# A change to a kernel

A Trainium2 kernel in Tile for eight cores. Each change is traced through the code before it is run; then its result is given, and at the end why.

## The inputs

From the reference program:

~~~python
kernel_name = 'mk_decoder_postln_d1_seqx_r4_0e3bf9'
~~~

The reference program's inputs, by name, type and shape, before any split over the cores:

~~~text
x: bfloat16 [8, 112, 512]
ctx_512: bfloat16 [8, 375, 128]
L0_attn_wq_down: bfloat16 [384, 512]
L0_attn_wq_up: bfloat16 [2048, 384]
L0_attn_wq_rope: bfloat16 [1024, 384]
L0_attn_q_norm_w: bfloat16 [384]
L0_attn_wkv_down: bfloat16 [128, 512]
L0_attn_kv_norm_w: bfloat16 [128]
L0_attn_wkv_up: bfloat16 [4096, 128]
L0_attn_wk_rope: bfloat16 [64, 512]
L0_attn_wo: bfloat16 [512, 2048]
L0_xattn_Wq: bfloat16 [512, 512]
L0_xattn_Wkv_expand: bfloat16 [1024, 128]
L0_xattn_Wout: bfloat16 [512, 512]
L0_ffn_gate_w: bfloat16 [512, 16]
L0_ffn_gate_b: bfloat16 [16]
L0_ffn_ew1: bfloat16 [16, 512, 128]
L0_ffn_eb1: bfloat16 [16, 128]
L0_ffn_ew2: bfloat16 [16, 128, 512]
L0_ffn_eb2: bfloat16 [16, 512]
L0_ffn_sw1: bfloat16 [2, 512, 2048]
L0_ffn_sb1: bfloat16 [2, 2048]
L0_ffn_sw2: bfloat16 [2, 2048, 512]
L0_ffn_sb2: bfloat16 [2, 512]
~~~

## The kernel

This version passes the check below. Parts that the changes do not touch are left out, as marked.

~~~python
import contextlib
import math
import ml_dtypes
import numpy as np
import concourse.bass as bass
import concourse.tile as tile
from concourse import mybir
from concourse.libnrt import PhysicalAddress, get_dma_mask_from_physical, logical_to_physical_core_id
BF = mybir.dt.bfloat16
F16 = mybir.dt.float16
F32 = mybir.dt.float32
ACT = mybir.ActivationFunctionType
ALU = mybir.AluOpType
AX = mybir.AxisListType
POOL = mybir.EngineType.Pool
T = 112
D = 512
# ... lines 18 to 20 left out
ARMS = 512
# ... lines 22 to 51 left out
        for two in range(2):
# ... lines 53 to 59 left out
def _peers(arm):
    base = arm.logical - arm.logical % 8
    out = []
    for r in range(8):
        pa = PhysicalAddress.from_phys(logical_to_physical_core_id(base + r, arm.node_id_4, trn_type="TRN2"))
        out.append((pa, get_dma_mask_from_physical(arm.pa.phys, pa.phys)))
    return out
def kernel(tc, ins, outs):
    nc = tc.nc
    out = outs[0]
    I = {k.replace("L0_", ""): v for k, v in ins.items()}
    V, S, P, G = nc.vector, nc.scalar, nc.tensor, nc.gpsimd
# ... lines 72 to 74 left out
    with contextlib.ExitStack() as st:
        pool = st.enter_context(tc.tile_pool(name="sb", bufs=1))
        wk = st.enter_context(tc.tile_pool(name="wk", bufs=2))
        pmm = st.enter_context(tc.tile_pool(name="pmm", bufs=4, space=bass.MemoryType.PSUM))
        ptp = st.enter_context(tc.tile_pool(name="ptp", bufs=2, space=bass.MemoryType.PSUM))
        pac = st.enter_context(tc.tile_pool(name="pac", bufs=1, space=bass.MemoryType.PSUM))
        def sb(shape, name, dt=BF):
            return pool.tile(shape, dt, name=name)
        def mm_t():
            return pmm.tile([128, 512], F32, name="mmp", tag="mm")
        def tp_t(dt=BF):
            return ptp.tile([128, 512 if dt == F32 else 1024], dt, name="tpp", tag="tp")
        def tm_t():
            return pmm.tile([128, 1024], BF, name="mmb", tag="mm")
        def acc_t(tag):
            return pac.tile([128, 512], F32, name="acc" + tag, tag="acc" + tag)
        S.preload_act_table_set("natural_log_exp_and_others")
        every = [sb([T, 4, D], f"every{h}") for h in range(2)]
        st.enter_context(tc.manual_schedule(engines=MANUAL))
# ... lines 94 to 96 left out
        wqd = sb([128, 3, 512], "wqd")
        wkd = sb([128, 2, 512], "wkd")
        nwb = sb([T, 512], "nwb")
        ctx = sb([T, 128], "ctx")
        gw = sb([128, 4, 16], "gw")
        gb = sb([T, 16], "gb")
        bia = sb([24, 128], "bia")
        b2 = sb([18, 512], "b2")
        sw1 = [sb([128, 4, 1024], f"sw1_{q}") for q in range(2)]
        sw2 = [sb([128, 8, 512], f"sw2_{q}") for q in range(2)]
        ew1 = sb([128, 8, 512], "ew1")
        ew2 = sb([128, 8, 512], "ew2")
        wkvu = sb([128, 8, 128], "wkvu")
        wqr = sb([128, 2, 384], "wqr")
        wos = sb([128, 4, 512], "wos")
        xwq = sb([128, 4, 128], "xwq")
        xwo = sb([128, 4, 128], "xwo")
        xwkv = sb([128, 2, 128], "xwkv")
        mineC = sb([128, 1280], "mineC", F16)
        scr = sb([1, 2], "scr", F16)
        wqu = sw2[1][:].rearrange("p a b -> p (a b)")[:, 0:1536].rearrange("p (k c) -> p k c", k=4)
        def load_ffn():
            nc.sync.dma_start(scr[:], agC[0:1, 0, 0:2])
            for q in range(2):
                src = I["ffn_sw1"][0, :, q * 1024 : (q + 1) * 1024].rearrange("(p k) h -> p k h", k=4)
                nc.sync.dma_start(sw1[q][:], src)
            for q in range(2):
                src = I["ffn_sw2"][0, q * 1024 : (q + 1) * 1024, :].rearrange("(j p) d -> p j d", p=128)
                nc.sync.dma_start(sw2[q][:], src)
            nc.sync.dma_start(ew1[:], I["ffn_ew1"].rearrange("e (p k) h -> p e (k h)", k=4))
            nc.sync.dma_start(ew2[:], I["ffn_ew2"].rearrange("e p d -> p e d"))
        wrv = I["attn_wk_rope"].rearrange("(i two) c -> two i c", two=2)
# ... lines 129 to 160 stand in the diff
        sinT = rope[:, T : 2 * T]
        cosN = rope[0:T, 2 * T : 2 * T + 32]
        sinN = rope[0:T, 2 * T + 32 : 2 * T + 96]
        warm = wk.tile([128, 512], BF, name="warm", bufs=1)
        V.memset(warm[:], 0.0)
        tp = tp_t(F32)
# ... lines 167 to 173 stand in the diff
            return t
        eps6 = const("eps6", 1e-6)
        eps5 = const("eps5", 1e-5)
        euler = const("euler", math.e)
        lsc = const("lsc", -0.5 * math.log(192.0))
# ... lines 179 to 184 left out
        id16 = sb([128, 128], "id16", F16)
        V.tensor_copy(id16[:], ident)
        a1 = [sb([128, 2, 3, 192], f"a1_{i}", F16) for i in range(4)]
        a2 = [sb([128, 2048], f"a2_{i}", F16) for i in range(4)]
        bo = [sb([128, 2048], f"bo_{i}", F16) for i in range(4)]
        agC = sb([128, 4, 1280], "agC", F16)
        x3 = sb([T, D], "x3")
# ... lines 192 to 194 left out
        a1f = [t[:].rearrange("p c ch f -> p (c ch f)") for t in a1]
# ... lines 196 to 199 left out
        def out_w(s):
            return bo[s][:]
        with tc.collective(
            replica_groups=[list(range(8))],
            shared_outs=[t[:] for t in (*a1[1:], *a2[1:], *bo[1:], agC, x2m, cx, ypm, *every)],
            sems=18,
        ) as cc:
            def piece(arm, src, dst, flip, k):
                pa = _peers(arm)[arm.logical % 8 ^ flip][0]
                return ([src], [bass.Dst(dst, rid=pa.rid, pnc=pa.pnc, write_sem=cc.sems[k].sem)])
            def send(*pieces):
                cc.remote_dma_fused(
                    [bass.RemoteDMATransfer(dma_engine_mask=0xFFFF, pieces=list(pieces), alu_op=bass.HOSTGEN_ALU_COPY)]
                )
            def exchange():
                for arm in tc.SwitchCoreId([POOL], n=ARMS):
                    me = arm.logical % 8
                    def both(src, dsts, k):
                        send(piece(arm, src, dsts[2], 2, k), piece(arm, src, dsts[1], 1, k + 1))
                    def forward(buf, k, j):
                        cc.wait_inc(cc.sems[k], 16, acquire=[buf[2][:]], block_collective=True)
                        flat = [t[:].rearrange("p a b c -> p (a b c)") if len(t.shape) == 4 else t[:] for t in buf[2:]]
                        send(piece(arm, flat[0], flat[1], 1, j))
                    both(a1f[0], a1f, 0)
                    both(a2[0][:], [t[:] for t in a2], 3)
                    forward(a1, 0, 2)
                    forward(a2, 3, 5)
                    both(bo[0][:], [t[:] for t in bo], 6)
                    mine, over = agC[:, me % 4, :], agC[:, (me ^ 2) % 4, :]
                    send(piece(arm, mineC[:], mine, 2, 9), piece(arm, mineC[:], mine, 1, 10), piece(arm, mineC[:], mine, 0, 10))
                    forward(bo, 6, 8)
                    cc.wait_inc(cc.sems[9], 16, acquire=[agC[:]], block_collective=True)
                    send(piece(arm, over, over, 1, 11))
                for i, buf in enumerate((a1, a2, bo)):
                    cc.wait_inc(cc.sems[3 * i + 1], 16, acquire=[buf[1][:]])
                    cc.wait_inc(cc.sems[3 * i + 2], 16, acquire=[buf[3][:]])
                cc.wait_inc(cc.sems[10], 32, acquire=[agC[:]])
                cc.wait_inc(cc.sems[11], 16, acquire=[agC[:]])
            tp = tp_t()
            for k in range(4):
                P.transpose(tp[:, k * T : (k + 1) * T], xs[:, k * 128 : (k + 1) * 128], ident[0:T, 0:T])
            xT = sb([128, 4, T], "xT")
            V.tensor_copy(xT[:].rearrange("p k t -> p (k t)"), tp[:, 0 : 4 * T])
# ... lines 243 to 256 stand in the diff
                P.matmul(ps2[0:T, 0:64], xT[:, k, :], wdT[:, k, 512:576], start=(k == 0), stop=(k == 3))
            tpr = tm_t()
            for i in range(6):
                P.transpose(tpr[:, i * 128 : (i + 1) * 128], wqr[:, i // 3, (i % 3) * 128 : (i % 3 + 1) * 128], ident)
            tv = tpr[:, 0:768].rearrange("p (i f) -> p i f", i=6)
            av = a1[0][:].rearrange("p c ch f -> p (c ch) f")
            junk = sb([T, 512], "junk")
            ss = sb([T, 2], "ss", F32)
            S.activation(junk[:, 0:384], ps[0:T, 0:384], ACT.Square, scale=1.0 / math.sqrt(384.0), accum_out=ss[:, 0:1])
            S.activation(junk[:, 384:512], ps[0:T, 384:512], ACT.Square, scale=1.0 / math.sqrt(128.0), accum_out=ss[:, 1:2])
            V.tensor_copy(av[:, :, 0:128], tv)
            V.tensor_copy(av[:, :, 128:192], tv[:, :, 0:64])
            lg = sb([T, 2], "lg", F32)
            S.activation(lg[:], ss[:], ACT.Ln, bias=eps6[0:T, :])
# ... lines 271 to 282 stand in the diff
            V.scalar_tensor_tensor(kvn[:], ps[0:T, 384:512], rst[:, 1:2], nwb[:, 384:512], ALU.mult, ALU.mult)
# ... lines 284 to 297 stand in the diff
                V.tensor_sub(krr[:, 2 + h, :, h, :], k1[:], krr[:, h, :, h, :])
            maskb = mask.unsqueeze(1).broadcast_to([T, 4, T])
            qaT = sb([128, 16, T], "qaT", F16)
            qhi = sb([128, 8, T], "qhi", F16)
            qlo = sb([128, 8, T], "qlo", F16)
            vv = sb([T, 16, 128], "vv", F16)
            y = acc_t("0")
            tiles = {}
            def f2(ap):
                return ap.rearrange("p a b -> p (a b)")
            def vproj(g):
                ps = mm_t()
                P.matmul(ps[0:T, :], kvcT[:], abs_w(g)[:, 1536:2048], start=True, stop=True)
                (S.copy if g % 2 else V.tensor_copy)(f2(vv[:, 4 * g : 4 * g + 4, :]), ps[0:T, :])
            def q_rope_mm(g):
                ps = mm_t()
                for sw in range(2):
                    for c in range(2):
                        for ch in range(3):
                            P.matmul(
                                ps[:, (2 * sw + c) * T : (2 * sw + c + 1) * T],
                                rope_w(g)[:, c, ch, 64 * sw : 64 * sw + 128],
                                qcT[:, ch, :],
                                start=(ch == 0),
                                stop=(ch == 2),
                            )
                tiles["qr", g] = ps
            def q_rope(g):
                ps = tiles["qr", g]
                t1 = wk.tile([128, 2, T], F32, name="t1")
                t2 = wk.tile([128, 2, T], F32, name="t2")
                V.tensor_mul(t1[:], ps[:, 0 : 2 * T].rearrange("p (c t) -> p c t", c=2), cosT.unsqueeze(1).broadcast_to([128, 2, T]))
                V.tensor_mul(
                    t2[:], ps[:, 2 * T : 4 * T].rearrange("p (c t) -> p c t", c=2), sinT.unsqueeze(1).broadcast_to([128, 2, T])
                )
                V.tensor_add(f2(t1[:]), f2(t1[:]), f2(t2[:]))
                S.copy(f2(qhi[:, 2 * g : 2 * g + 2, :]), f2(t1[:]))
                tiles["t1", g] = t1
            def q_low(g):
                V.tensor_sub(f2(qlo[:, 2 * g : 2 * g + 2, :]), f2(tiles["t1", g][:]), f2(qhi[:, 2 * g : 2 * g + 2, :]))
            def q_abs(g):
                ps = mm_t()
                for j in range(4):
                    for ch in range(3):
                        P.matmul(
                            ps[:, j * T : (j + 1) * T],
                            abs_w(g)[:, ch * 512 + j * 128 : ch * 512 + (j + 1) * 128],
                            qcT[:, ch, :],
                            start=(ch == 0),
                            stop=(ch == 2),
                        )
                S.copy(f2(qaT[:, 4 * g : 4 * g + 4, :]), ps[:, 0 : 4 * T])
            def scores(g):
                ps = mm_t()
                P.matmul(ps[0:T, 0 : 4 * T], ident[0:T, 0:T], maskb, start=True, stop=False)
                for v in range(2):
                    for c in range(2):
                        o = ps[0:T, 2 * c * T : 2 * (c + 1) * T]
                        P.matmul(o, qhi[:, 2 * g + c, :], kpad[:, 2 * v : 2 * v + 2, :], start=False, stop=False)
                for j in range(4):
                    P.matmul(ps[0:T, j * T : (j + 1) * T], qaT[:, 4 * g + j, :], kvcT[:], start=False, stop=False)
                for c in range(2):
# ... lines 360 to 415 stand in the diff
                    for j in range(4):
                        P.transpose(
                            tp[:, hh * 512 + j * 128 : hh * 512 + (j + 1) * 128],
                            wos[:, j, (2 * hf + hh) * 128 : (2 * hf + hh + 1) * 128],
                            ident,
# ... lines 421 to 465 stand in the diff
                for c in range(4):
                    P.matmul(
                        ps[:, c * T : (c + 1) * T],
                        agC[:, c // 2, 1024 + (c % 2) * 128 : 1152 + (c % 2) * 128],
                        ctxT[:],
# ... lines 471 to 532 stand in the diff
            x1T = sb([128, 4, T], "x1T", F16)
            V.tensor_copy(f2(x1T[:]), tp[:, 0 : 4 * T])
            V.tensor_sub(hl1[:, 1, :], x32[:], hl1[:, 0, :])
            qpT = sb([128, 4, T], "qpT", F16)
            busy(idle, 1)
            ps = acc_t("1")
            for c in range(4):
                for k in range(4):
                    P.matmul(
                        ps[:, c * T : (c + 1) * T],
                        agC[:, c, k * 128 : (k + 1) * 128],
                        x1T[:, k, :],
# ... lines 545 to 551 stand in the diff
            for c in range(4):
# ... lines 553 to 566 stand in the diff
                    sh[:],
                    sx[j][0:T, 0 : 4 * T].rearrange("p (j k) -> p j k", j=4),
                    nmx[j][:].unsqueeze(2).broadcast_to([T, 4, T]),
                )
                return sh
            def x_exp(j, sh):
                p = wk.tile([T, 4, T], F16, name=f"px{j}", bufs=1)
                if sh is not None:
                    S.activation(f2(p[:]), f2(sh[:]), ACT.Exp)
# ... lines 576 to 582 stand in the diff
                    P.transpose(tp[0:T, c * T : (c + 1) * T], px[j][:, c, :], id16[0:T, 0:T])
                pT = wk.tile([T, 4, T], F16, name=f"pTx{j}", bufs=1)
                copy(f2(pT[:]), tp[0:T, 0 : 4 * T])
                pTx[j] = pT
            def x_pv(j):
                for c in range(4):
                    h = 4 * c + j
                    P.matmul(po[c // 2][:, h % 8, :], pTx[j][:, c, :], v33[:, h, :], start=True, stop=True)
# ... lines 591 to 624 stand in the diff
                    P.transpose(
                        tp[:, i * T : (i + 1) * T], xon[:, 4 * c : 4 * c + 4, :].rearrange("p h d -> p (h d)"), id16[0:T, 0:T]
                    )
                tps.append(tp)
# ... lines 629 to 637 stand in the diff
            def x2_transposes(e):
                tp = tp_t(F16)
# ... lines 640 to 646 stand in the diff
                send(piece(arm, f2(x2T[:, 0:4, :]), f2(x2m[:]), 1, 12))
            cc.wait_inc(cc.sems[12], 16, acquire=[x2m[:]])
            units = [(0, 0), (0, 4), (0, 8)] + [(1, c) for c in range(0, 24, 4)] + [(0, 12), (0, 16), (0, 20)]
            ys = {}
            hps = {}
            hTs = {}
            def w1(u):
                who, first = units[u]
# ... lines 655 to 662 left out
            def gelu(u):
                who, first = units[u]
                hT = wk.tile([128, 4, T], BF, name="hT", bufs=4)
                for j in range(4):
                    n = first + j
                    S.activation(hT[:, j, :], hps[u][:, j * T : (j + 1) * T], ACT.Gelu, bias=b1[:, n : n + 1])
                if first >= 16:
                    hg = wk.tile([128, 4, T], BF, name="hG", bufs=4)
# ... lines 671 to 688 stand in the diff
            w1(1)
            ps = tp_t(F32)
            for k in range(8):
                P.matmul(ps[0:T, 0:16], x2T[:, k, :], gw[:, k % 4, :], start=(k == 0), stop=(k == 7))
            gelu(0)
            gl = sb([T, 16], "gl", F32)
            V.tensor_add(gl[:], ps[0:T, 0:16], gb[:])
# ... lines 696 to 698 left out
            V.tensor_scalar(ga[:], gl[:], top[:, 0:1], None, ALU.subtract)
            ge = sb([T, 16], "ge", F32)
            G.tensor_tensor(ge[:], euler[0:T, :].broadcast_to([T, 16]), ga[:], ALU.pow)
# ... lines 702 to 709 stand in the diff
            V.tensor_reduce(gs[:], ge[:], AX.X, ALU.add)
            gr = sb([T, 1], "gr", F32)
            V.reciprocal(gr[:], gs[:])
            gm = sb([T, 16], "gm", F32)
            V.tensor_scalar(gm[:], gl[:], top[:, 1:2], gr[:], ALU.is_ge, ALU.mult)
# ... lines 715 to 731 left out
            def combine():
# ... lines 733 to 736 left out
                for arm in tc.SwitchCoreId([POOL], n=ARMS):
                    h = arm.logical % 2
                    send(
                        piece(arm, cT[8 * (1 - h) : 8 * (1 - h) + 8, :], cx[:, 1, :], 1, 13),
                        piece(arm, cT[8 * h : 8 * h + 8, :], cx[:, 0, :], 0, 13),
                    )
# ... lines 743 to 749 stand in the diff
                    bcast(2 * u - 13)
                w1(u)
                gelu(u - 1)
                w2(u - 2)
                if u == 10:
                    half = sb([T, D], "half", F16)
                    V.tensor_copy(half[:], ys[1][0:T, :])
                    for arm in tc.SwitchCoreId([POOL], n=ARMS):
                        send(piece(arm, half[:], ypm[:], 1, 14))
                    cc.wait_inc(cc.sems[14], 16, acquire=[ypm[:]])
            gelu(11)
# ... lines 761 to 769 stand in the diff
                cc.remote_dma_fused(
                    [
                        bass.RemoteDMATransfer(
                            dma_engine_mask=m,
                            srcs=[x3[:]],
                            dsts=[bass.Dst(every[me // 4][:, me % 4, :], rid=pa.rid, pnc=pa.pnc, write_sem=cc.sems[16 + me // 4].sem)],
# ... lines 776 to 779 left out
                if me == 0:
                    for half, inc in ((0, 64), (1, 32)):
                        cc.wait_inc(cc.sems[16 + half], inc, acquire=[every[half][:]])
                        nc.sync.dma_start(out[4 * half : 4 * half + 4].rearrange("r t d -> t r d"), every[half][:])
~~~

## The check

Each version is built for the chip and then run in the instruction-level simulator with its race detector on. The run must end, and the outputs must be finite and agree with the reference within bounds. A version can fail by a data race, a semaphore race, a deadlock, NaN or inf, wrong values, a read of memory that it has not written, or a refusal by the build. The simulator fills memory that was never written with NaN and refuses most reads of bytes that still belong to an earlier tile. Tile gives a tile its slot at its first write; tiles of one tag take their slots in the order in which the code first writes them, while other ready work may be reordered; a deadlock over slots is found when the kernel is built.

## Change 1, to the kernel above

~~~diff
--- before.py
+++ after.py
@@ -129,32 +129,32 @@
         wqv = I["attn_wq_rope"].rearrange("(h hi two) c -> two hi h c", h=2, two=2)
         nc.sync.dma_start(con[:, 0:128], cdram[:, 0:128])
         nc.scalar.dma_start(xs[:], I["x"][0, :, :])
-        nc.sync.dma_start(wkd[:, 0, :], I["attn_wkv_down"][:, :])
-        nc.scalar.dma_start(wkd[0:32, 1, :], wrv[0])
-        nc.sync.dma_start(wqd[:, 0, :], I["attn_wq_down"][0:128, :])
+        nc.sync.dma_start(wqd[:], I["attn_wq_down"].rearrange("(j p) d -> p j d", p=128))
+        nc.scalar.dma_start(wkd[:, 0, :], I["attn_wkv_down"][:, :])
+        nc.sync.dma_start(wkd[0:32, 1, :], wrv[0])
         nc.scalar.dma_start(wkd[32:64, 1, :], wrv[1])
-        for j in range(1, 3):
-            nc.sync.dma_start(wqd[:, j, :], I["attn_wq_down"][128 * j : 128 * j + 128, :])
         for e in range(2):
             nc.sync.dma_start(wqr[64 * e : 64 * e + 64], wqv[e])
+        nc.sync.dma_start(wkvu[:], I["attn_wkv_up"].rearrange("(h p) c -> p h c", p=128))
+        nc.sync.dma_start(nwb[:, 0:384], I["attn_q_norm_w"].rearrange("(o e) -> o e", o=1).broadcast_to([T, 384]))
+        nc.sync.dma_start(nwb[:, 384:512], I["attn_kv_norm_w"].rearrange("(o e) -> o e", o=1).broadcast_to([T, 128]))
         nc.sync.dma_start(rope[0:T, 2 * T :], rdram[0:T, 2 * T :])
         nc.sync.dma_start(wqu, I["attn_wq_up"].rearrange("(h p) c -> p h c", p=128))
-        nc.sync.dma_start(nwb[:, 0:384], I["attn_q_norm_w"].rearrange("(o e) -> o e", o=1).broadcast_to([T, 384]))
-        nc.sync.dma_start(nwb[:, 384:512], I["attn_kv_norm_w"].rearrange("(o e) -> o e", o=1).broadcast_to([T, 128]))
-        nc.sync.dma_start(wkvu[:], I["attn_wkv_up"].rearrange("(h p) c -> p h c", p=128))
         nc.sync.dma_start(rope[:, 0 : 2 * T], rdram[:, 0 : 2 * T])
         nc.sync.dma_start(con[0:T, 128:240], cdram[0:T, 128:240])
-        nc.sync.dma_start(wos[:], I["attn_wo"].rearrange("(j p) c -> p j c", p=128))
-        nc.sync.dma_start(xwq[:], I["xattn_Wq"].rearrange("p (k c) -> p k c", k=4))
-        nc.sync.dma_start(xwkv[:], I["xattn_Wkv_expand"].rearrange("(k p) c -> p k c", p=128))
-        nc.sync.dma_start(xwo[:], I["xattn_Wout"].rearrange("(k p) c -> p k c", p=128))
-        nc.sync.dma_start(ctx[:], I["ctx_512"][0, 0:T, :])
-        nc.sync.dma_start(bia[0:16, :], I["ffn_sb1"].rearrange("s (j p) -> (s j) p", p=128))
-        nc.sync.dma_start(bia[16:24, :], I["ffn_eb1"][:, :])
-        nc.sync.dma_start(gw[:], I["ffn_gate_w"].rearrange("(p k) e -> p k e", k=4))
-        nc.sync.dma_start(gb[:], I["ffn_gate_b"].rearrange("(o e) -> o e", o=1).broadcast_to([T, 16]))
-        nc.sync.dma_start(b2[0:16, :], I["ffn_eb2"][:, :])
-        nc.sync.dma_start(b2[16:18, :], I["ffn_sb2"][:, :])
+        def load_wo():
+            nc.sync.dma_start(wos[:], I["attn_wo"].rearrange("(j p) c -> p j c", p=128))
+        def load_small():
+            nc.sync.dma_start(xwq[:], I["xattn_Wq"].rearrange("p (k c) -> p k c", k=4))
+            nc.sync.dma_start(xwkv[:], I["xattn_Wkv_expand"].rearrange("(k p) c -> p k c", p=128))
+            nc.sync.dma_start(xwo[:], I["xattn_Wout"].rearrange("(k p) c -> p k c", p=128))
+            nc.sync.dma_start(ctx[:], I["ctx_512"][0, 0:T, :])
+            nc.sync.dma_start(bia[0:16, :], I["ffn_sb1"].rearrange("s (j p) -> (s j) p", p=128))
+            nc.sync.dma_start(bia[16:24, :], I["ffn_eb1"][:, :])
+            nc.sync.dma_start(gw[:], I["ffn_gate_w"].rearrange("(p k) e -> p k e", k=4))
+            nc.sync.dma_start(gb[:], I["ffn_gate_b"].rearrange("(o e) -> o e", o=1).broadcast_to([T, 16]))
+            nc.sync.dma_start(b2[0:16, :], I["ffn_eb2"][:, :])
+            nc.sync.dma_start(b2[16:18, :], I["ffn_sb2"][:, :])
         ident = con[:, 0:128]
         mask = con[0:T, 128:240]
         cosT = rope[:, 0:T]
@@ -167,7 +167,7 @@
         def busy(out, n):
             for _ in range(n):
                 P.matmul(out[:, 0:512], warm[:, 0:128], warm[:], start=True, stop=True)
-        busy(tp, 8)
+        busy(tp, 7)
         def const(name, val):
             t = sb([128, 1], name, F32)
             V.memset(t[:], val)
@@ -243,14 +243,14 @@
             wdT = sb([128, 4, 576], "wdT")
             ps = acc_t("0")
             ps2 = acc_t("1")
-            for j in (3, 4, 0, 1, 2):
+            for j in (0, 1, 2, 3, 4):
                 tp = tm_t() if j < 3 else tp_t()
                 n = 64 if j == 4 else 128
                 for k in range(4):
                     src = wqd[:, j, k * 128 : (k + 1) * 128] if j < 3 else wkd[0:n, j - 3, k * 128 : (k + 1) * 128]
                     P.transpose(tp[:, k * 128 : k * 128 + n], src, ident[0:n, 0:n])
                 tv = tp[:, 0:512].rearrange("p (k n) -> p k n", k=4)
-                (S.copy if j in (3, 0) else V.tensor_copy)(wdT[:, :, j * 128 : j * 128 + n], tv[:, :, 0:n])
+                (S.copy if j in (0, 3) else V.tensor_copy)(wdT[:, :, j * 128 : j * 128 + n], tv[:, :, 0:n])
             for k in range(4):
                 P.matmul(ps[0:T, :], xT[:, k, :], wdT[:, k, 0:512], start=(k == 0), stop=(k == 3))
             for k in range(4):
@@ -271,12 +271,6 @@
             rst = sb([T, 2], "rst", F32)
             S.activation(rst[:, 0:1], lg[:, 0:1], ACT.Exp, scale=-0.5, bias=lsc[0:T, :])
             S.activation(rst[:, 1:2], lg[:, 1:2], ACT.Exp, scale=-0.5)
-            k1 = sb([T, 2, 32], "k1", F32)
-            k2 = sb([T, 2, 32], "k2", F32)
-            V.tensor_mul(k1[:], ps2[0:T, 0:64].rearrange("p (two i) -> p two i", two=2), cosN.unsqueeze(1).broadcast_to([T, 2, 32]))
-            V.tensor_mul(k2[:, 0, :], ps2[0:T, 32:64], sinN[:, 0:32])
-            V.tensor_mul(k2[:, 1, :], ps2[0:T, 0:32], sinN[:, 32:64])
-            V.tensor_add(k1[:], k1[:], k2[:])
             qn = sb([T, 384], "qn", F16)
             kvn = sb([T, 128], "kvn", F16)
             V.scalar_tensor_tensor(qn[:], ps[0:T, 0:384], rst[:, 0:1], nwb[:, 0:384], ALU.mult, ALU.mult)
@@ -284,14 +278,32 @@
             qcT = sb([128, 3, T], "qcT", F16)
             kvcT = sb([128, T], "kvcT", F16)
             kpad = sb([128, 4, T], "kpad", F16)
-            busy(acc_t("1"), 4)
+            def absorb(ch, copy):
+                pa = mm_t() if ch < 3 else tm_t()
+                for hh in range(4):
+                    o = pa[:, hh * 128 : hh * 128 + 128]
+                    if ch < 3:
+                        P.matmul(o, wqu[:, hh, ch * 128 : (ch + 1) * 128], wkvu[:, 2 * hh, :], start=True, stop=True)
+                    else:
+                        P.transpose(o, wkvu[:, 2 * hh + 1, :], ident)
+                copy(a2[0][:, ch * 512 : (ch + 1) * 512], pa[:, 0:512])
+            busy(acc_t("1"), 2)
+            absorb(3, S.copy)
             tp = tp_t(F16)
             for j in range(3):
                 P.transpose(tp[:, j * T : (j + 1) * T], qn[:, j * 128 : (j + 1) * 128], id16[0:T, 0:T])
             P.transpose(tp[:, 3 * T : 4 * T], kvn[:], id16[0:T, 0:T])
-            busy(acc_t("1"), 2)
             V.tensor_copy(qcT[:].rearrange("p k t -> p (k t)"), tp[:, 0 : 3 * T])
             S.copy(kvcT[:], tp[:, 3 * T : 4 * T])
+            absorb(0, S.copy)
+            k1 = sb([T, 2, 32], "k1", F32)
+            k2 = sb([T, 2, 32], "k2", F32)
+            V.tensor_mul(k1[:], ps2[0:T, 0:64].rearrange("p (two i) -> p two i", two=2), cosN.unsqueeze(1).broadcast_to([T, 2, 32]))
+            V.tensor_mul(k2[:, 0, :], ps2[0:T, 32:64], sinN[:, 0:32])
+            V.tensor_mul(k2[:, 1, :], ps2[0:T, 0:32], sinN[:, 32:64])
+            V.tensor_add(k1[:], k1[:], k2[:])
+            absorb(1, V.tensor_copy)
+            absorb(2, S.copy)
             for h in range(2):
                 V.tensor_copy(krr[:, h, :, h, :], k1[:])
             for h in range(2):
@@ -360,56 +372,67 @@
                     o = ps[0:T, 2 * c * T : 2 * (c + 1) * T]
                     P.matmul(o, qlo[:, 2 * g + c, :], kpad[:, 0:2, :], start=False, stop=(c == 1))
                 tiles["s", g] = ps
-            def row_max(g):
-                nm = wk.tile([T, 4], F32, name="nm")
+            def part(kind, g, js, shape, dt):
+                if js[0] == 0:
+                    tiles[kind, g] = wk.tile(shape, dt, name=kind)
+                return tiles[kind, g]
+            ALL4 = (0, 1, 2, 3)
+            def row_max(g, js=ALL4):
+                nm = part("nm", g, js, [T, 4], F32)
+                a, n = js[0], len(js)
                 V.tensor_reduce(
-                    nm[:], tiles["s", g][0:T, 0 : 4 * T].rearrange("p (j k) -> p j k", j=4), AX.X, ALU.max, negate=True
+                    nm[:, a : a + n],
+                    tiles["s", g][0:T, a * T : (a + n) * T].rearrange("p (j k) -> p j k", j=n),
+                    AX.X,
+                    ALU.max,
+                    negate=True,
                 )
-                tiles["nm", g] = nm
-            def exps(g):
+            def exps(g, js=ALL4):
                 ps, nm = tiles["s", g], tiles["nm", g]
-                p = wk.tile([T, 4, T], F16, name="p")
-                z = wk.tile([T, 4], F32, name="z")
-                for j in range(4):
+                p = part("p", g, js, [T, 4, T], F16)
+                z = part("z", g, js, [T, 4], F32)
+                for j in js:
                     S.activation(
                         p[:, j, :], ps[0:T, j * T : (j + 1) * T], ACT.Exp, bias=nm[:, j : j + 1], accum_out=z[:, j : j + 1]
                     )
-                tiles["p", g] = (p, z)
-            def normalise(g):
-                p, z = tiles["p", g]
-                rz = wk.tile([T, 4], F32, name="rz")
-                V.reciprocal(rz[:], z[:])
-                pn = wk.tile([T, 4, T], F16, name="pn")
-                for j in range(4):
+            def normalise(g, js=ALL4):
+                p, z = tiles["p", g], tiles["z", g]
+                rz = part("rz", g, js, [T, 4], F32)
+                pn = part("pn", g, js, [T, 4, T], F16)
+                a, n = js[0], len(js)
+                V.reciprocal(rz[:, a : a + n], z[:, a : a + n])
+                for j in js:
                     V.tensor_scalar_mul(pn[:, j, :], p[:, j, :], rz[:, j : j + 1])
-                tiles["pn", g] = pn
-            def transp(g):
+            def transp(g, js=ALL4, copy=V.tensor_copy):
                 tp = tp_t(F16)
-                for j in range(4):
+                a, n = js[0], len(js)
+                for j in js:
                     P.transpose(tp[0:T, j * T : (j + 1) * T], tiles["pn", g][:, j, :], id16[0:T, 0:T])
-                pT = wk.tile([T, 4, T], F16, name="pT")
-                V.tensor_copy(f2(pT[:]), tp[0:T, 0 : 4 * T])
-                tiles["pT", g] = pT
-            def pv(g):
+                pT = part("pT", g, js, [T, 4, T], F16)
+                copy(f2(pT[:, a : a + n, :]), tp[0:T, a * T : (a + n) * T])
+            def pv(g, js=ALL4, copy=S.copy):
                 pT = tiles["pT", g]
-                po = acc_t("1")
-                for j in range(4):
+                if js[0] == 0:
+                    tiles["po", g] = acc_t("1")
+                po = tiles["po", g]
+                a, n = js[0], len(js)
+                for j in js:
                     P.matmul(po[:, j * T : (j + 1) * T], vv[:, 4 * g + j, :], pT[:, j, :], start=True, stop=True)
-                oT = wk.tile([128, 4, T], F16, name="oT")
-                S.copy(f2(oT[:]), po[:, 0 : 4 * T])
-                tiles["o", g] = oT
-            def oproj(g):
+                oT = part("oT", g, js, [128, 4, T], F16)
+                copy(f2(oT[:, a : a + n, :]), po[:, a * T : (a + n) * T])
+            def oproj(g, js=ALL4, halves=1):
                 if g == 0:
                     P.matmul(y[0:T, :], ident[0:T, 0:T], xs[:], start=True, stop=False)
-                for j in range(4):
-                    h = 4 * g + j
-                    P.matmul(
-                        y[0:T, :],
-                        tiles["o", g][:, j, :],
-                        out_w(g)[:, j * 512 : (j + 1) * 512],
-                        start=False,
-                        stop=(h == 15),
-                    )
+                w = 512 // halves
+                for h in range(halves):
+                    for j in js:
+                        P.matmul(
+                            y[0:T, h * w : (h + 1) * w],
+                            tiles["oT", g][:, j, :],
+                            out_w(g)[:, j * 512 + h * w : j * 512 + (h + 1) * w],
+                            start=False,
+                            stop=(g == 3 and j == 3),
+                        )
             def out_cols(hf):
                 tp = tm_t()
                 for hh in range(2):
@@ -421,45 +444,39 @@
                         )
                 (S.copy if hf else V.tensor_copy)(bo[0][:, hf * 1024 : (hf + 1) * 1024], tp[:])
             q_rope_mm(0)
+            q_rope(0)
+            nc.sync.dma_start(scr[:], qcT[0:1, 0, 0:2])
+            load_wo()
             tp = tp_t(F16)
             for v in range(4):
                 P.transpose(tp[:, v * T : (v + 1) * T], krr[:, v].rearrange("p a b c -> p (a b c)"), id16[0:T, 0:T])
             S.copy(kpad[:].rearrange("p k t -> p (k t)"), tp[:, 0 : 4 * T])
-            q_rope(0)
-            for ch in range(4):
-                pa = mm_t() if ch < 3 else tm_t()
-                for hh in range(4):
-                    o = pa[:, hh * 128 : hh * 128 + 128]
-                    if ch < 3:
-                        P.matmul(o, wqu[:, hh, ch * 128 : (ch + 1) * 128], wkvu[:, 2 * hh, :], start=True, stop=True)
-                    else:
-                        P.transpose(o, wkvu[:, 2 * hh + 1, :], ident)
-                (S.copy if ch % 2 else V.tensor_copy)(a2[0][:, ch * 512 : (ch + 1) * 512], pa[:, 0:512])
             q_abs(0)
-            out_cols(0)
+            nc.sync.dma_start(scr[:], qaT[0:1, 0, 0:2])
+            load_small()
             q_low(0)
             scores(0)
             row_max(0)
-            out_cols(1)
             exps(0)
             vproj(0)
-            tp = tm_t()
-            for k in range(4):
-                P.transpose(tp[:, k * 128 : (k + 1) * 128], xwq[:, k, :], ident)
-                P.transpose(tp[:, 512 + k * 128 : 640 + k * 128], xwo[:, k, :], ident)
-            V.tensor_copy(mineC[:, 0:1024], tp[:])
-            tp = tp_t()
-            for k in range(2):
-                P.transpose(tp[:, k * 128 : (k + 1) * 128], xwkv[:, k, :], ident)
-            P.transpose(tp[:, 256 : 256 + T], ctx[:], ident[0:T, 0:T])
-            P.transpose(tp[:, 384:408], bia[:], ident[0:24, 0:24])
-            S.copy(mineC[:, 1024:1280], tp[:, 0:256])
+            out_cols(0)
+            out_cols(1)
+            def late_prep():
+                tp = tm_t()
+                for k in range(4):
+                    P.transpose(tp[:, k * 128 : (k + 1) * 128], xwq[:, k, :], ident)
+                    P.transpose(tp[:, 512 + k * 128 : 640 + k * 128], xwo[:, k, :], ident)
+                V.tensor_copy(mineC[:, 0:1024], tp[:])
+                tp = tp_t()
+                for k in range(2):
+                    P.transpose(tp[:, k * 128 : (k + 1) * 128], xwkv[:, k, :], ident)
+                P.transpose(tp[:, 256 : 256 + T], ctx[:], ident[0:T, 0:T])
+                P.transpose(tp[:, 384:408], bia[:], ident[0:24, 0:24])
+                S.copy(mineC[:, 1024:1280], tp[:, 0:256])
+                S.copy(ctxT[:], tp[:, 256 : 256 + T])
+                V.tensor_copy(b1[:], tp[:, 384:408])
             ctxT = sb([128, T], "ctxT")
-            S.copy(ctxT[:], tp[:, 256 : 256 + T])
             b1 = sb([128, 24], "b1", F32)
-            V.tensor_copy(b1[:], tp[:, 384:408])
-            exchange()
-            load_ffn()
             xkT = sb([128, 4, T], "xkT", F16)
             def xkeys():
                 ps = mm_t()
@@ -471,62 +488,86 @@
                         start=True,
                         stop=True,
                     )
-                S.copy(f2(xkT[:]), ps[:, 0 : 4 * T])
+                S.activation(f2(xkT[:]), ps[:, 0 : 4 * T], ACT.Copy, scale=1.0 / math.sqrt(32.0))
             def xvals():
                 ps = mm_t()
                 P.matmul(ps[0:T, :], ctxT[:], agC[:, 2:4, 1024:1280], start=True, stop=True)
                 V.tensor_copy(v33[:, :, 0:32], ps[0:T, :].rearrange("p (h d) -> p h d", h=16))
-            for g in range(4):
-                if g > 0:
-                    scores(g)
-                    row_max(g)
-                    transp(g - 1)
-                    exps(g)
-                if g < 3:
-                    q_rope_mm(g + 1)
-                    q_rope(g + 1)
+            q_rope_mm(1)
+            q_rope(1)
+            late_prep()
+            exchange()
+            load_ffn()
+            q_low(1)
+            normalise(0)
+            q_abs(1)
+            vproj(1)
+            for g in range(1, 3):
+                scores(g)
+                row_max(g)
+                transp(g - 1)
+                exps(g)
+                q_rope_mm(g + 1)
+                q_rope(g + 1)
                 if g > 1:
                     oproj(g - 2)
-                if g > 0:
-                    pv(g - 1)
+                pv(g - 1)
                 normalise(g)
-                if g < 3:
-                    q_low(g + 1)
-                    q_abs(g + 1)
-                    vproj(g + 1)
+                q_low(g + 1)
+                q_abs(g + 1)
+                vproj(g + 1)
+            A, B = (0, 1), (2, 3)
+            scores(3)
+            row_max(3, A)
+            exps(3, A)
+            row_max(3, B)
+            transp(2)
+            exps(3, B)
+            oproj(1)
+            pv(2, copy=V.tensor_copy)
+            normalise(3, A)
+            transp(3, A)
+            oproj(2)
+            normalise(3, B)
+            pv(3, A)
+            transp(3, B)
             xkeys()
+            oproj(3, A)
+            pv(3, B)
             xvals()
-            oproj(2)
-            transp(3)
-            pv(3)
-            oproj(3)
+            oproj(3, B, 2)
             def layernorm(yps, nm):
-                st6 = sb([T, 6], "st" + nm, F32)
-                V.bn_stats(st6[:], yps)
+                st6 = sb([T, 2, 6], "st" + nm, F32)
+                for h in range(2):
+                    V.bn_stats(st6[:, h, :], yps[:, 256 * h : 256 * h + 256])
                 mv = sb([T, 2], "mv" + nm, F32)
                 V.bn_aggr(mv[:], st6[:])
-                rs = sb([T, 1], "rs" + nm, F32)
                 l = sb([T, 1], "l" + nm, F32)
                 S.activation(l[:], mv[:, 1:2], ACT.Ln, bias=eps5[0:T, :])
+                rs = sb([T, 1], "rs" + nm, F32)
                 S.activation(rs[:], l[:], ACT.Exp, scale=-0.5)
-                return mv[:, 0:1], rs
+                nmr = sb([T, 1], "nmr" + nm, F32)
+                V.scalar_tensor_tensor(nmr[:], mv[:, 0:1], -1.0, rs[:], ALU.mult, ALU.mult)
+                return mv[:, 0:1], rs, nmr
+            def norm(o, yps, stats):
+                mu, rs, nmr = stats
+                V.tensor_scalar(o[:, 0:256], yps[:, 0:256], mu, rs[:], ALU.subtract, ALU.mult)
+                S.activation(o[:, 256:512], yps[:, 256:512], ACT.Identity, bias=nmr[:], scale=rs[:])
             def norm_hi(yps, nm, table=None):
-                mu, rs = layernorm(yps, nm)
+                stats = layernorm(yps, nm)
+                hl = sb([T, 2, D], "hl" + nm, F16)
+                norm(hl[:, 0, :], yps, stats)
                 if table:
                     S.preload_act_table_set(table)
-                hl = sb([T, 2, D], "hl" + nm, F16)
-                V.tensor_scalar(hl[:, 0, :], yps, mu, rs[:], ALU.subtract, ALU.mult)
-                nmr = sb([T, 1], "nmr" + nm, F32)
-                V.scalar_tensor_tensor(nmr[:], mu, -1.0, rs[:], ALU.mult, ALU.mult)
                 x32 = sb([T, D], "x32" + nm, F32)
-                S.activation(x32[:], yps, ACT.Identity, bias=nmr[:], scale=rs[:])
+                S.activation(x32[:], yps, ACT.Identity, bias=stats[2][:], scale=stats[1][:])
                 return hl, x32
             hl1, x32 = norm_hi(y[0:T, :], "1")
             sx = [mm_t() for _ in range(4)]
             for j in range(4):
                 P.matmul(sx[j][0:T, 0 : 4 * T], ident[0:T, 0:T], maskb, start=True, stop=False)
             idle = acc_t("1")
-            busy(idle, 5)
+            busy(idle, 3)
             tp = tp_t(F16)
             for k in range(4):
                 P.transpose(tp[:, k * T : (k + 1) * T], hl1[:, 0, k * 128 : (k + 1) * 128], id16[0:T, 0:T])
@@ -545,7 +586,7 @@
                         start=(k == 0),
                         stop=(k == 3),
                     )
-            V.tensor_scalar_mul(f2(qpT[:]), ps[:, 0 : 4 * T], 1.0 / math.sqrt(32.0))
+            V.tensor_copy(f2(qpT[:]), ps[:, 0 : 4 * T])
             y = acc_t("0")
             for e in range(2):
                 P.matmul(y[0:T, :], id16[0:T, 0:T], hl1[:, e, :], start=(e == 0), stop=False)
@@ -553,14 +594,14 @@
                 for j in range(4):
                     rows = slice(32 * j, 32 * j + 32)
                     P.matmul(sx[j][0:T, c * T : (c + 1) * T], qpT[rows, c, :], xkT[rows, c, :], start=False, stop=(c == 3))
-            nmx, px = [], []
+            nmx, px = {}, {}
             pTx = {}
             def x_max(j):
                 nm = wk.tile([T, 4], F32, name=f"nmx{j}", bufs=1)
                 V.tensor_reduce(
                     nm[:], sx[j][0:T, 0 : 4 * T].rearrange("p (j k) -> p j k", j=4), AX.X, ALU.max, negate=True
                 )
-                nmx.append(nm)
+                nmx[j] = nm
             def x_shift(j):
                 sh = wk.tile([T, 4, T], F32, name="sh")
                 V.tensor_add(
@@ -576,7 +617,7 @@
                 else:
                     for c in range(4):
                         S.activation(p[:, c, :], sx[j][0:T, c * T : (c + 1) * T], ACT.Exp, bias=nmx[j][:, c : c + 1])
-                px.append(p)
+                px[j] = p
             def x_transp(j, copy):
                 tp = tp_t(F16)
                 for c in range(4):
@@ -591,34 +632,33 @@
             idle = acc_t("1")
             busy(idle, 4)
             x_max(0)
+            x_exp(0, None)
             x_max(1)
-            sh1 = x_shift(1)
-            x_exp(0, None)
-            x_exp(1, sh1)
-            x_max(2)
+            x_exp(1, None)
             x_max(3)
             sh3 = x_shift(3)
-            x_transp(0, S.copy)
-            busy(idle, 1)
+            x_exp(3, sh3)
+            x_max(2)
+            x_exp(2, None)
+            po = [t[0:T, 0:264].rearrange("p (h d) -> p h d", h=8) for t in (mm_t(), mm_t())]
+            x_transp(0, V.tensor_copy)
+            busy(idle, 2)
             x_transp(1, V.tensor_copy)
             busy(idle, 1)
-            x_exp(2, None)
-            x_exp(3, sh3)
-            po = [t[0:T, 0:264].rearrange("p (h d) -> p h d", h=8) for t in (acc_t("1"), mm_t())]
             x_pv(0)
+            x_transp(3, V.tensor_copy)
             x_pv(1)
+            busy(idle, 1)
             x_transp(2, V.tensor_copy)
-            x_transp(3, V.tensor_copy)
+            x_pv(3)
             x_pv(2)
-            x_pv(3)
             xon = sb([T, 16, 32], "xon", F16)
-            idle = mm_t()
             tps = []
             for u in range(2):
                 rz = wk.tile([T, 8], F32, name="rzx")
                 V.reciprocal(rz[:], po[u][:, :, 32])
                 V.tensor_mul(xon[:, 8 * u : 8 * u + 8, :], po[u][:, :, 0:32], rz[:].unsqueeze(2).broadcast_to([T, 8, 32]))
-                busy(idle, 2 - u)
+                busy(idle, 1)
                 tp = tp_t(F16)
                 for i in range(2):
                     c = 2 * u + i
@@ -629,9 +669,17 @@
             for u in range(2):
                 oT = wk.tile([128, 2, T], F16, name="oTx")
                 (V.tensor_copy if u else S.copy)(f2(oT[:]), tps[u][:, 0 : 2 * T])
-                for i in range(2):
-                    c = 2 * u + i
-                    P.matmul(y[0:T, :], oT[:, i, :], agC[:, c, 512:1024], start=False, stop=(c == 3))
+                for h in range(u + 1):
+                    cols = slice(256 * h, 256 * h + 256) if u else slice(0, 512)
+                    for i in range(2):
+                        c = 2 * u + i
+                        P.matmul(
+                            y[0:T, cols],
+                            oT[:, i, :],
+                            agC[:, c, 512 + cols.start : 512 + cols.stop],
+                            start=False,
+                            stop=(c == 3),
+                        )
             hl2, x32 = norm_hi(y[0:T, :], "2", "gelu_and_others")
             x2T = sb([128, 8, T], "x2T", F16)
             x2v = hl2[:].rearrange("t e (p k) -> t e k p", k=4)
@@ -640,7 +688,7 @@
                 for k in range(4):
                     P.transpose(tp[:, k * T : (k + 1) * T], x2v[:, e, k, :], id16[0:T, 0:T])
                 V.tensor_copy(f2(x2T[:, 4 * e : 4 * e + 4, :]), tp[:, 0 : 4 * T])
-            busy(idle, 7)
+            busy(idle, 4)
             x2_transposes(0)
             busy(idle, 1)
             for arm in tc.SwitchCoreId([POOL], n=ARMS):
@@ -671,18 +719,15 @@
                     V.tensor_mul(hg[:], hT[:], cb[:, first - 16 : first - 12, who, :])
                     hT = hg
                 hTs[u] = hT
-            def w2(u):
+            def w2(u, halves=1):
                 who, first = units[u]
-                for j in range(4):
-                    n = first + j
-                    w = sw2[n // 8][:, n % 8, :] if n < 16 else ew2[:, n - 16, :]
-                    P.matmul(
-                        ys[who][0:T, :],
-                        hTs[u][:, j, :],
-                        w,
-                        start=(who == 1 and n == 0),
-                        stop=(n == 23),
-                    )
+                step = 512 // halves
+                for h in range(halves):
+                    cols = slice(h * step, (h + 1) * step)
+                    for j in range(4):
+                        n = first + j
+                        w = sw2[n // 8][:, n % 8, cols] if n < 16 else ew2[:, n - 16, cols]
+                        P.matmul(ys[who][0:T, cols], hTs[u][:, j, :], w, start=(who == 1 and n == 0), stop=(n == 23))
             w1(0)
             V.tensor_sub(hl2[:, 1, :], x32[:], hl2[:, 0, :])
             x2_transposes(1)
@@ -702,8 +747,7 @@
             w1(2)
             gelu(1)
             y = ys[0] = acc_t("0")
-            for e in range(2):
-                P.matmul(y[0:T, :], id16[0:T, 0:T], hl2[:, e, :], start=(e == 0), stop=False)
+            P.matmul(y[0:T, :], id16[0:T, 0:T], hl2[:, 0, :], start=True, stop=False)
             ys[1] = acc_t("1")
             w2(0)
             gs = sb([T, 1], "gs", F32)
@@ -743,7 +787,7 @@
                 cc.wait_inc(cc.sems[13], 32, acquire=[cx[:]])
                 P.matmul(y[0:T, :], cT[:], b2[:], start=False, stop=False)
             for u in range(4, 12):
-                if u == 5:
+                if u == 6:
                     combine()
                 if u in (7, 8):
                     bcast(2 * u - 14)
@@ -761,9 +805,8 @@
             S.preload_act_table_set("natural_log_exp_and_others")
             w2(10)
             P.matmul(y[0:T, :], id16[0:T, 0:T], ypm[:], start=False, stop=False)
-            w2(11)
-            mu, rs = layernorm(y[0:T, :], "3")
-            V.tensor_scalar(x3[:], y[0:T, :], mu, rs[:], ALU.subtract, ALU.mult)
+            w2(11, 2)
+            norm(x3, y[0:T, :], layernorm(y[0:T, :], "3"))
             for arm in tc.SwitchCoreId([POOL, mybir.EngineType.SP], n=ARMS):
                 pa, m = _peers(arm)[0]
                 me = arm.logical % 8
~~~

### Trace

**1. Hunks in order.**
- Loads: `wqd` becomes one DMA; `wkvu` and `nwb` move earlier; `load_wo` and `load_small` are deferred.
- `busy(tp, 7)`: bank of tag "tp".
- `wdT` loop: order 0..4 instead of 3, 4, 0, 1, 2.
- `k1`/`k2` move down. `absorb(ch, copy)` fills `a2[0]` earlier, through tag "mm".
- Attention helpers take `js`, `copy` and `halves`; `part` makes tiles for nm, p, z, rz, pn, pT and oT.
- Main sequence: `scr` DMAs gate the late loads; `late_prep` becomes a function; `q_rope_mm(1)` and `q_rope(1)` stand before `late_prep()` and `exchange()`; group 3 is split into A and B.
- `xkT` now carries the 1/sqrt(32) scale; `qpT` is a plain copy.
- `layernorm` uses two bn_stats; `norm` is split over VectorE and ScalarE.
- Cross attention: order 0, 1, 3, 2; `po` is two "mm" tiles; `idle` is acc "1".
- `y` and `w2` are split by column halves. The `hl2` low term leaves `ys[0]`. `combine` moves to u == 6.

**2. Loads.** `wqd` is [128, 3, 512], and `rearrange("(j p) d -> p j d", p=128)` gives the same slices as the three former DMAs. `scr` is [1, 2] F16, and `qcT` and `qaT` are F16, so no cast is asked of the SP queue. `qcT` is written by the `V.tensor_copy` before the first gate, and `qaT` by `q_abs(0)` before the second. Neither needs `wos`, `xwq`, `ctx` or `bia`. `out_cols(0)` follows `load_wo`, and `late_prep` follows `load_small`. No cycle here.

**3. absorb.** Does `a2[0]` still get all 2048 columns? ch = 3 writes 1536:2048, ch = 0 writes 0:512, ch = 1 writes 512:1024 and ch = 2 writes 1024:1536. All four precede `q_abs(0)`. `wqu` lies in `sw2[1]`; `load_ffn` overwrites it only after `absorb(2)` in the code. `k1` is now computed after `ps2` has waited in acc "1". Does `busy(acc_t("1"), 2)` need that bank while `ps2` still has readers? The `V.tensor_mul(k1[:], ps2...)` stands after that `busy`, and `pac` has bufs=1, so the new acc "1" tile can be written only when `ps2` is released. PE runs `busy`, then `absorb(3)`, then the transposes of `qn`; VectorE then copies `qcT` from `tp` and only afterwards reads `ps2`.

**4. Following that to its end.** If PE and VectorE issue in code order, PE stops at `busy(acc_t("1"), 2)` until the last `ps2` read, the `k2[:, 1, :]` multiply. VectorE reaches that read only after `V.tensor_copy(qcT..., tp[:, 0 : 3 * T])`. That copy needs the `P.transpose` of `qn`, which PE issues after `busy`. So PE waits on VectorE and VectorE waits on PE. The old code had the four `k1`/`k2` operations before `busy(acc_t("1"), 4)`, so there `ps2` was free.

Does `ps2` really hold acc "1"? `ps2 = acc_t("1")` stands just after `ps = acc_t("0")` in the context lines, and `P.matmul(ps2[0:T, 0:64], ...)` writes it. `acc_t` uses `name="acc" + tag, tag="acc" + tag` from `pac` with bufs=1. One slot holds one live tile, and `ps2` lives until its last reader. The cycle is closed:
- `busy` write → release of `ps2`;
- release → `k1`/`k2` multiplies on VectorE;
- these, in VectorE order → `qcT` copy;
- `qcT` copy → `qn` transposes;
- these, in PE order → `busy` write.

**5. Does the order hold?** `st.enter_context(tc.manual_schedule(engines=MANUAL))` is entered before these lines; `MANUAL` is on a left-out line. If VectorE or PE were not in it, the scheduler could hoist the multiplies or hold back `busy`. The multiplies' inputs are `ps2`, `cosN` and `sinN`, all ready, so a free VectorE could take them first. The code's hand-placed `busy` fillers and staged copies make sense only if PE and VectorE keep the written order.

**6. Early q_rope_mm(1).** It reads `rope_w(1)[:, c, ch, 64 * sw : 64 * sw + 128]`, a shape that fits `a1` ([128, 2, 3, 192]); the body of `rope_w` is left out. `a1[1]` is filled by the partner through `both(a1f[0], a1f, 0)`, and the local guard is `cc.wait_inc(cc.sems[3 * i + 1], 16, acquire=[buf[1][:]])` inside `exchange()`. That call now stands after `q_rope_mm(1)`, whereas the old loop came after it. Nothing printed orders the read with the remote write, so this would be an unordered or unwritten read. It is a second fault, met only when the program runs.

**7. "mm" slots (4).** Counting from `wdT`: j = 0, 1, 2 and `tpr` are 1-4, the absorbs 5-8, `q_rope_mm(0)` 9, `q_abs(0)` 10, `scores(0)` 11, `vproj(0)` 12, `out_cols` 13 and 14, `q_rope_mm(1)` 15. Tile 15 can take the slot of `scores(0)`, released by `exps(0)`, which is earlier. At the end `sx` takes all four; `po[0]` and `po[1]` can take the slots of `sx[0]` and `sx[1]`, freed by `x_exp(0, None)` and `x_exp(1, None)`, both before `x_pv(0)`. No cycle in this tag.

**8. Group 3 halves.** `pv(3, A)` writes columns 0:224 and `pv(3, B)` 224:448 of one acc "1" tile. Each matmul has start=True, which clears bits but not data (the Trainium skill's PSUM page), so half A survives. `xkeys` and `xvals` use "mm". The matmuls of `oproj(3, B, 2)` address both halves of `y`, with `stop` at j = 3 in each half.

**9. Norms and tail.** `bn_aggr` over [T, 2, 6] merges two equal counts. `norm` has VectorE and ScalarE read halves of one bank, a collision by the PSUM page unless ordered; Tile orders two engines on one bank of a tensor. The 1/sqrt(32) scale moved from `qpT` to `xkT` exactly once. Dropping `hl2[:, 1, :]` from `ys[0]` loses only an F16 rounding residue, about 2^-11 relative. `w2(11, 2)` covers both halves. All finite and small.

**10. Weighing.** At least two faults stand. The slot cycle on acc "1" in steps 3-4 rests on printed lines plus in-order issue under `manual_schedule`, and a deadlock over slots is found when the kernel is built, before any simulation. The early read of `a1[1]` would show as a race or an unwritten read only at run time. The forecast is therefore that the build finds the deadlock between `busy(acc_t("1"), 2)` and the late `ps2` reads; if the order were looser, the `a1[1]` read would be next.

Verdict before the run: it deadlocks (chance of passing: 4 in 100).

### Result

The version deadlocked.

~~~text
concourse.bass_interp.DeadlockException: Deadlock detected!
Tile acc1_273 (needed by I-274, InstMatmult from kernel.py::169) is waiting for a slot of tag 'acc1' (without tag= or offset=, a tile's tag is its name) of pool 'pac' (bufs=1); all of that tag's slots are held by acc1_209.
If the tiles on a line above must be live at the same time, raise bufs= for their tag or give some of them another tag.
Core 0, ins I-275, InstMatmult from kernel.py::169 deadlocked waiting for instruction I-274, InstMatmult from kernel.py::169 to start in instruction I-275
Core 0, ins I-277, InstMatmult from kernel.py::288 deadlocked waiting for instruction I-275, InstMatmult from kernel.py::169 to start in instruction I-277
Core 0, ins I-278, InstMatmult from kernel.py::288 deadlocked waiting for instruction I-277, InstMatmult from kernel.py::288 to start in instruction I-278
Core 0, ins I-279, InstMatmult from kernel.py::288 deadlocked waiting for instruction I-277, InstMatmult from kernel.py::288 to start in instruction I-279
Core 0, ins I-281, InstTensorCopy from kernel.py::289 deadlocked waiting for instruction I-278, InstMatmult from kernel.py::288 to complete in instruction I-281
Core 0, ins I-281, InstTensorCopy from kernel.py::289 deadlocked waiting for instruction I-280, InstMatmult from kernels/t
~~~

## Why change 1 failed

Another version passed the same check. Against the failing version (the hunks that bear on the fault; 4 others are left out):

~~~diff
--- before.py
+++ after.py
@@ -211,28 +211,32 @@
                 cc.remote_dma_fused(
                     [bass.RemoteDMATransfer(dma_engine_mask=0xFFFF, pieces=list(pieces), alu_op=bass.HOSTGEN_ALU_COPY)]
                 )
-            def exchange():
+            def fan_out(arm, src, dsts, k):
+                send(piece(arm, src, dsts[2], 2, k), piece(arm, src, dsts[1], 1, k + 1))
+            def forward(arm, src, dst, wait, k, landed):
+                cc.wait_inc(cc.sems[wait], 16, acquire=[landed], block_collective=True)
+                send(piece(arm, src, dst, 1, k))
+            def exchange_queries():
+                a2f = [t[:] for t in a2]
+                for arm in tc.SwitchCoreId([POOL], n=ARMS):
+                    fan_out(arm, a1f[0], a1f, 0)
+                    fan_out(arm, a2f[0], a2f, 3)
+                    forward(arm, a1f[2], a1f[3], 0, 2, a1[2][:])
+                    forward(arm, a2f[2], a2f[3], 3, 5, a2f[2])
+                for i, buf in enumerate((a1, a2)):
+                    cc.wait_inc(cc.sems[3 * i + 1], 16, acquire=[buf[1][:]])
+                    cc.wait_inc(cc.sems[3 * i + 2], 16, acquire=[buf[3][:]])
+            def exchange_outputs():
+                bof = [t[:] for t in bo]
                 for arm in tc.SwitchCoreId([POOL], n=ARMS):
                     me = arm.logical % 8
-                    def both(src, dsts, k):
-                        send(piece(arm, src, dsts[2], 2, k), piece(arm, src, dsts[1], 1, k + 1))
-                    def forward(buf, k, j):
-                        cc.wait_inc(cc.sems[k], 16, acquire=[buf[2][:]], block_collective=True)
-                        flat = [t[:].rearrange("p a b c -> p (a b c)") if len(t.shape) == 4 else t[:] for t in buf[2:]]
-                        send(piece(arm, flat[0], flat[1], 1, j))
-                    both(a1f[0], a1f, 0)
-                    both(a2[0][:], [t[:] for t in a2], 3)
-                    forward(a1, 0, 2)
-                    forward(a2, 3, 5)
-                    both(bo[0][:], [t[:] for t in bo], 6)
+                    fan_out(arm, bof[0], bof, 6)
                     mine, over = agC[:, me % 4, :], agC[:, (me ^ 2) % 4, :]
                     send(piece(arm, mineC[:], mine, 2, 9), piece(arm, mineC[:], mine, 1, 10), piece(arm, mineC[:], mine, 0, 10))
-                    forward(bo, 6, 8)
-                    cc.wait_inc(cc.sems[9], 16, acquire=[agC[:]], block_collective=True)
-                    send(piece(arm, over, over, 1, 11))
-                for i, buf in enumerate((a1, a2, bo)):
-                    cc.wait_inc(cc.sems[3 * i + 1], 16, acquire=[buf[1][:]])
-                    cc.wait_inc(cc.sems[3 * i + 2], 16, acquire=[buf[3][:]])
+                    forward(arm, bof[2], bof[3], 6, 8, bof[2])
+                    forward(arm, over, over, 9, 11, agC[:])
+                cc.wait_inc(cc.sems[7], 16, acquire=[bo[1][:]])
+                cc.wait_inc(cc.sems[8], 16, acquire=[bo[3][:]])
                 cc.wait_inc(cc.sems[10], 32, acquire=[agC[:]])
                 cc.wait_inc(cc.sems[11], 16, acquire=[agC[:]])
             tp = tp_t()
@@ -287,7 +291,7 @@
                     else:
                         P.transpose(o, wkvu[:, 2 * hh + 1, :], ident)
                 copy(a2[0][:, ch * 512 : (ch + 1) * 512], pa[:, 0:512])
-            busy(acc_t("1"), 2)
+            busy(tp_t(F32), 2)
             absorb(3, S.copy)
             tp = tp_t(F16)
             for j in range(3):
@@ -461,6 +465,7 @@
             vproj(0)
             out_cols(0)
             out_cols(1)
+            exchange_queries()
             def late_prep():
                 tp = tm_t()
                 for k in range(4):
~~~

The blamed instructions are the two matmuls of `busy(acc_t("1"), 2)`: I-274 needs tile `acc1_273`, and the only slot of tag `acc1` in pool `pac` (bufs=1) is held by `acc1_209`. The holder is `ps2 = acc_t("1")`: every line between its matmuls and this `busy` is printed, and none takes another tile of that tag.

The change moved the `k1`/`k2` multiplies, the last readers of `ps2`, below the `qcT` copy. On PE, the written order is `busy`, `absorb(3, S.copy)`, the `qn` transposes. On VectorE it is the `qcT` copy, then the multiplies. So `busy` waits for the multiplies, they wait behind the copy, the copy needs the transposes, and those stand behind `busy`. The message prints the PE part: I-275 waits for I-274, and I-277, a transpose in `absorb`, for I-275. The ScalarE copy I-281 of the same `absorb` waits for the transpose I-278. The excerpt ends before the `qn` and `qcT` part, so that half is read from the code.

The deciding rule comes from the message and the code: a one-slot tag holds one live tile. In the passing kernel the multiplies stood above `busy(acc_t("1"), 4)`, so VectorE could release `ps2` first.

The repair, `busy(tp_t(F32), 2)`, takes the filler's bank from tag `tp`. This cures the cycle, since the next `acc1` tile, in `pv(0)`, comes after the multiplies.

On a chip. The build stops while the instructions are being ordered, so no program exists and nothing reaches a chip.

The trace in hindsight. Steps 3 and 4 decided it, and the message confirms the tag, the single slot and the blocked `busy` matmuls. Step 5 leaned on the left-out `MANUAL` line and guessed engine order from the fillers; the deadlock bears that order out.

Step 6 rested partly on the left-out body of `rope_w`. Its fault, `q_rope_mm(1)` reading `a1[1]` before the receive is declared, is not run; `acquire` covers only later accesses, so it likely stands. The passing version lacks it: `exchange_queries()` now declares those waits before `q_rope_mm(1)`.

To carry over. When readers of a tile in a one-slot pool move later under a manually kept engine order, check each following tile of that tag: its first write must not stand ahead of work those readers queue behind.
